# A change to a kernel

A Trainium2 kernel in raw Bass. Each change is traced through the code before it is run; then its result is given, and at the end why.

## The inputs

The reference program's inputs, by name, type and shape:

~~~text
x: float32 [10000, 1024]
src: int32 [5000]
dst: int32 [5000]
L0_gnn_rms_w: float32 [1024]
L0_gnn_W_down: float32 [1024, 256]
L0_gnn_Wl: float32 [256, 256]
L0_gnn_Wr: float32 [256, 256]
L0_gnn_att: float32 [4, 64]
L0_gnn_W_up: float32 [256, 1024]
L0_ffn_w1: float32 [64, 1024]
L0_ffn_b1: float32 [64]
L0_ffn_w2: float32 [1024, 64]
L0_ffn_b2: float32 [1024]
L1_gnn_W: float32 [1024, 1024]
L1_gnn_b: float32 [1024]
L1_ffn_w_gate: int32 [48, 1024]
L1_ffn_w_up: int32 [48, 1024]
L1_ffn_w_down: int32 [1024, 48]
~~~

## The kernel

This version passes the check below. Parts that the changes do not touch are left out, as marked.

~~~python
from contextlib import ExitStack
import concourse.bass as bass
# ... lines 3 to 8 stand in the diff
AX = mybir.AxisListType
RMAX = bass.bass_isa.ReduceOp.absmax
P = 128
N, D, E = 10000, 1024, 5000
HID, HEADS, FFN1, FFN2 = 256, 4, 64, 48
HD = HID // HEADS
KT = D // P
TPB = 4
BLK = TPB * P
NB = -(-N // BLK)
NP = NB * BLK
NT = NP // P
ET = -(-E // P)
EP = ET * P
UPROW = 64
LN_EPS, RMS_EPS, DEN_EPS = 1e-5, 1e-6, 1e-16
SLOPE, QP, MIN_RANGE = 0.2, 127.0, 1e-6
# ... lines 26 to 31 stand in the diff
        self.eng, self.sem, self.base, self.n = eng, sem, base, 0
    def link(self, ins):
        self.n += 1
        ins.then_inc(self.sem, 1)
        self.eng.wait_ge(self.sem, self.base + self.n)
def rsqrt_rest(nc, ch, var, sd, r, tmp):
    ch.link(nc.vector.reciprocal(r, sd))
    ch.link(nc.vector.tensor_tensor(tmp, r, r, ALU.mult))
    ch.link(nc.vector.tensor_tensor(tmp, tmp, var, ALU.mult))
    ch.link(nc.vector.tensor_scalar(tmp, tmp, -0.5, 1.5, ALU.mult, ALU.add))
    ch.link(nc.vector.tensor_tensor(r, r, tmp, ALU.mult))
def build(nc, x, xT, src_row, dst_row, src_col, dst_col, rms_w, W_down, Wl, Wr, att, W_up,
          w1T, b1, w2T, b2, gcnT, gcn_b, w_gateT, w_upT, w_downT, ident_in, out):
    T = nc.dram_tensor("node_rows", [NP, 2 * HID], FP32).ap()
    X1 = nc.dram_tensor("x1_rows", [NP, D], FP32).ap()
    X3 = nc.dram_tensor("x3_rows", [NP, D], FP32).ap()
    HP = nc.dram_tensor("h_rows", [NP, D], FP32).ap()
    DIS_D = nc.dram_tensor("dis_rows", [NP, 1], FP32).ap()
    by_src = [nc.dram_tensor(f"by_src_{n}", [EP, 1], FP32).ap() for n in ("src", "dst")]
# ... lines 51 to 66 stand in the diff
        sbk, _, _ = maker(keep)
        ident = sbk("ident", [P, P])
        identb = sbk("identb", [P, P], BF16)
        dis = sbk("dis", [P, NT])
        e127 = sbk("e127", [P, 1])
        scal = sbk("scal", [P, 16])
        w1q = sbk("w1q", [P, KT, FFN1], BF16)
        w2q = sbk("w2q", [FFN1 + 3, D], BF16)
        b1c = sbk("b1c", [FFN1, 2])
        with ExitStack() as ctx:
            sb, ps, sem = maker(ctx)
# ... lines 78 to 105 left out
            s_w = sem("small_weights")
            s_const = sem("constants")
            s_chain = sem("sort_dve_chain")
# ... lines 109 to 116 left out
            s_sd = sem("degree_sqrt")
# ... lines 118 to 123 left out
            with nc.Block() as block:
                @block.sync
                def _(sp):
                    for s in (s_shift, s_hist):
                        sp.sem_inc(s, LEAD)
# ... lines 129 to 131 left out
                    for dst, s in ((ident[:, :], ident_in), (w2[:, :], w2T), (b2r[:, 0, :], b2), (b1c[:, 0:1], b1)):
                        sp.dma_start(dst, s).then_inc(s_w, 16)
                    sp.dma_start(w1[:, :, :], w1T.rearrange("(k p) h -> p k h", p=P)).then_inc(s_w, 16)
                    sp.wait_ge(s_b2, 1)
                    for k in range(3):
                        sp.dma_start(w2q[FFN1 + k:FFN1 + k + 1, :], b2p[:, k, :]).then_inc(s_b2in, 16)
                    sp.wait_ge(s_b2in, 48)
                    sp.wait_ge(s_dis, 1)
                    with nc.allow_non_contiguous_dma(reason="one value of every node"):
                        sp.dma_start(DIS_D.rearrange("(t p) o -> p (t o)", p=P), dis[:, :]).then_inc(s_end, 16)
                    sp.wait_ge(s_end, 16)
                @block.gpsimd
                def _(pool):
# ... lines 145 to 166 left out
                def _(act):
                    act.wait_ge(s_key, 1)
                    with act.Fori(0, ET) as t:
                        act.wait_ge(s_shift, LEAD + t)
                        nc.scalar.activation(junk_act[:, :], key[1][:, :], ACT.Sign, bias=col[1][:, bass.ds(t, 1)],
                                             scale=-1.0, accum_out=count[1][:, bass.ds(t, 1)]).then_inc(s_sign, 1)
                    act.wait_ge(s_deg, 1)
                    nc.scalar.activation(deg[:, 1, :], deg[:, 0, :], ACT.Sqrt).then_inc(s_sd, 1)
                @block.vector
                def _(dve):
# ... lines 177 to 189 left out
                    nc.vector.tensor_reduce(wmax[0:FFN1, 1:2], w2[:, :], AX.X, ALU.max,
                                            apply_absolute_value=True).then_inc(s_wmax, 1)
# ... lines 192 to 242 left out
                def _(pe):
                    pe.wait_ge(s_const, 7)
                    nc.tensor.matmul(hist[:, :], zero[:, :], zero[:, 0:NT], start=True, stop=False)
                    with pe.Fori(0, ET // 2) as i:
                        for u in range(2):
                            pe.wait_ge(s_hot, i * 2 + u + 1)
                            nc.tensor.matmul(hist[:, :], one_lo[:, u, :], one_hi[:, u, :], start=False,
                                             stop=False).then_inc(s_hist, 1)
                    nc.tensor.matmul(hist[:, :], zero[:, :], zero[:, 0:NT], start=False, stop=True).then_inc(s_hist, 1)
# ... lines 252 to 258 left out
            xb = sb("xb", [P, 2, TPB, D])
            xdT = sb("xdT", [P, 2, 2, BLK])
            lr = sb("lr", [P, 2, TPB, 2 * HID])
            st = sb("st", [P, 2, TPB, 2, 6])
            mv = sb("mv", [P, 2, TPB, 2])
            small = sb("small", [P, 2, 4, TPB])
# ... lines 265 to 389 left out
        with ExitStack() as ctx:
# ... lines 391 to 426 left out
            with nc.Block() as block:
                @block.sync
                def _(sp):
                    for s in (s_lgt, s_lge, s_oe, s_res, s_o):
                        sp.sem_inc(s, LEAD)
                    sp.dma_start(KB[:, :], by_dst[0][:, 0].partition_broadcast(P)).then_inc(s_in, 16)
                    with nc.allow_non_contiguous_dma(reason="one value of every edge"):
                        sp.dma_start(cols[:, 0, :], by_dst[0].rearrange("(t p) o -> p (t o)", p=P)).then_inc(s_in, 16)
                        sp.dma_start(cols[:, 1, :], by_dst[1].rearrange("(t p) o -> p (t o)", p=P)).then_inc(s_in, 16)
                        sp.dma_start(cols[:, 2, 0:ET - 1], by_dst[0][1:EP - P + 1].rearrange(
                            "(t p) o -> p (t o)", p=P)).then_inc(s_in, 16)
                        sp.dma_start(cols[0:P - 1, 2, ET - 1:ET], by_dst[0][EP - P + 1:EP]).then_inc(s_in, 16)
                        sp.dma_start(cols[P - 1:P, 2, ET - 1:ET], by_dst[0][0:1]).then_inc(s_in, 16)
                    sp.dma_start(a_row[:, :], att.partition_broadcast(P)).then_inc(s_in, 16)
# ... lines 441 to 460 left out
                def _(act):
                    for k in range(2):
                        act.wait_ge(s_dif, k + 1)
                        nc.scalar.activation(lg[k][:, :], lg[k][:, :], ACT.Exp).then_inc(s_exp, 1)
                    with act.Fori(0, NE) as i:
                        for s in range(2):
                            act.wait_ge(s_o, LEAD + i * 2 + s + 1)
                            act.wait_ge(s_res, LEAD + i * 2 + s)
                            nc.scalar.activation(OS[:, s, :], p_o[:, s, 0:HID], ACT.Copy).then_inc(s_oe, 1)
                @block.vector
                def _(dve):
# ... lines 472 to 488 left out
                    base = ch.n
                    STEPS = 4
                    with dve.Fori(0, NE) as i:
                        for s in range(2):
# ... lines 493 to 508 left out
                            nc.vector.tensor_reduce(lgc[:, s, :], msg[:, s, :].rearrange("p (a c) -> p a c", c=HD),
                                                    AX.X, ALU.add).then_inc(s_lgc, 1)
# ... lines 511 to 524 left out
                    for k in range(2):
                        nc.vector.tensor_tensor(lg[k][:, :], lg[k][:, :], lg[2][:, :],
                                                ALU.subtract).then_inc(s_dif, 1)
# ... lines 528 to 533 left out
                    dve.sem_inc(s_sc, 1)
# ... lines 535 to 559 left out
                def _(pe):
                    with pe.Fori(0, NE) as i:
                        for s in range(2):
                            pe.wait_ge(s_lgc, i * 2 + s + 1)
                            pe.wait_ge(s_lge, LEAD + i)
                            for k in range(2):
                                last = nc.tensor.transpose(p_lg[:, k, s, :], lgc[:, s, k * HEADS:(k + 1) * HEADS],
                                                           ident[:, :])
                            last.then_inc(s_lgt, 1)
                    pe.wait_ge(s_sc, 1)
                    for t in range(ET):
                        for j, k in enumerate((0, 1, 3)):
                            last = nc.tensor.transpose(p_w[:, j, t * HEADS:(t + 1) * HEADS],
                                                       lg[k][:, t * P:(t + 1) * P], ident[0:HEADS, 0:HEADS])
                    last.then_inc(s_pt, 1)
                    with pe.Fori(0, NE) as i:
                        for s in range(2):
                            t = i * 2 + s
                            pe.wait_ge(s_v, t + 1)
                            nc.tensor.matmul(p_o[:, s, 0:HID], SM[:, s, 0, :],
                                             XS[:, bass.ds(t, 1), :].rearrange("p o c -> p (o c)"),
                                             start=True, stop=False)
# ... lines 582 to 587 stand in the diff
            r1 = sbn("r1", [P, NT])
# ... lines 589 to 605 stand in the diff
            dve.wait_ge(*x_ready(j))
        for h in range(2):
            last = nc.vector.bn_stats(st[:, j, h, :], xs[:, j, h * 512:(h + 1) * 512])
    ch.link(last)
    nc.vector.memset(small[:, 4, :], 0.0)
    for j in range(TPB):
        last = nc.vector.bn_aggr(mv[:, j, :], st[:, j])
    ch.link(last)
    ch.link(nc.vector.tensor_scalar(small[:, 0, :], mv[:, :, 1], LN_EPS, None, ALU.add))
    dve.sem_inc(s_var, 1)
    ch.link(nc.vector.tensor_scalar(small[:, 3, :], mv[:, :, 0], -1.0, None, ALU.mult))
# ... lines 617 to 625 stand in the diff
    x1 = sb("x1_mix", [P, 2, TPB, D])
    gap = sb("gap", [P, 2, D])
    st = sb("st_mix", [P, TPB, 2, 6])
    mv = sb("mv_mix", [P, TPB, 2])
    small = sb("small_mix", [P, 5, TPB])
# ... lines 631 to 636 stand in the diff
    s_g_free = sem("g_used")
    s_x_free = sem("mix_x_used")
    s_t = sem("g_turned")
    s_te = sem("g_copied")
    s_p = sem("update_in_psum")
    s_x1 = sem("x1_ready")
    s_var = sem("mix_var")
    s_sd = sem("mix_sd")
    s_mean = sem("mix_mean")
    s_gap = sem("gap_ready")
    s_far = sem("gap_used")
    s_out = [sem(f"x1_stored{s}") for s in range(2)]
    with nc.Block() as block:
        @block.sync
        def _(sp):
# ... lines 652 to 657 stand in the diff
                    sp.wait_ge(s_g_free, b + 1)
# ... lines 659 to 664 stand in the diff
            pe.sem_inc(s_g_free, 2)
            with pe.Fori(0, NB // 2) as i:
                for s in range(2):
                    b = i * 2 + s
                    pe.wait_ge(s_g[s], i * 16 + 16)
                    pe.wait_ge(s_te, LEAD + b * 2)
                    for m in range(2):
                        for j in range(TPB):
                            last = nc.tensor.transpose(p_t[:, m, j * P:(j + 1) * P], g[:, s, j, m * P:(m + 1) * P],
                                                       ident[:, :])
                        last.then_inc(s_t, 1)
                    pe.wait_ge(s_te, LEAD + b * 2 + 2)
# ... lines 677 to 686 left out
        def _(act):
            with act.Fori(0, NB // 2) as i:
                for s in range(2):
                    b = i * 2 + s
                    for m in range(2):
                        act.wait_ge(s_t, b * 2 + m + 1)
                        nc.scalar.activation(gT[:, s, m, :], p_t[:, m, :], ACT.Copy).then_inc(s_te, 1)
                    act.sem_inc(s_g_free, 1)
                    act.wait_ge(s_x1, LEAD + b * TPB + TPB)
                    act.dma_start(rows(X1, i, s, D), x1[:, s]).then_inc(s_out[s], 16)
                    act.wait_ge(s_var, b + 1)
                    nc.scalar.activation(small[:, 1, :], small[:, 0, :], ACT.Sqrt).then_inc(s_sd, 1)
                    act.wait_ge(s_mean, b + 1)
                    for j in range(TPB):
                        t = b * TPB + j
                        act.wait_ge(s_far, LEAD + t - 1) if j > 1 else (act.wait_ge(s_far, LEAD + b * TPB) if j == 0 else None)
                        nc.scalar.activation(gap[:, j % 2, :], x1[:, s, j, :], ACT.Abs,
                                             bias=small[:, 3, j:j + 1]).then_inc(s_gap, 1)
            for s in range(2):
                act.wait_ge(s_out[s], LEAD + NB // 2 * 16)
# ... lines 707 to 717 stand in the diff
                        dve.wait_ge(s_p, b * TPB + j + 1)
                        nc.vector.tensor_tensor(x1[:, s, j, :], p_x[:, j % 2, :], xb[:, s, j, :],
                                                ALU.add).then_inc(s_x1, 1)
                    dve.wait_ge(s_x1, LEAD + b * TPB + TPB)
                    dve.sem_inc(s_x_free, 1)
                    block_stats(nc, ch, x1[:, s], st, mv, small, s_var, s_sd, b + 1, dve)
                    ch.link(nc.vector.tensor_copy(r1[:, bass.ds(b * TPB, TPB)], small[:, 2, :]))
                    ch.link(nc.vector.tensor_copy(mean1[:, bass.ds(b * TPB, TPB)], small[:, 3, :]))
                    dve.sem_inc(s_mean, 1)
                    for j in range(TPB):
                        dve.wait_ge(s_gap, b * TPB + j + 1)
                        nc.vector.tensor_reduce(far1[:, bass.ds(b * TPB + j, 1)], gap[:, j % 2, :], AX.X,
                                                ALU.max).then_inc(s_far, 1)
                    assert ch.n == STEPS, ch.n
def quant1(nc, made, rows, X1, identb, w1q, b1c, scal, mean1, r1, far1, hT, hmax):
    sb, ps, sem = made
# ... lines 734 to 736 left out
    xb = sb("xb_q", [P, 2, TPB, D])
    y = sb("y_q", [P, 2, D])
    yq = sb("yq", [P, 2, D], BF16)
    yT = sb("yT_q", [P, 2, KT, BLK], BF16)
    p_t = ps("p_t_q", [P, 2, D], BF16)
    p_h = ps("p_h_q", [P, 2, BLK])
    s_chain = sem("quant_chain")
# ... lines 744 to 746 left out
    s_x = [sem(f"q_x1_loaded{s}") for s in range(2)]
    s_x_free = sem("q_x1_used")
    s_y = sem("scaled")
    s_yq = sem("rounded")
    s_t = sem("q_turned")
    s_te = sem("q_copied")
    s_h = sem("h_in_psum")
    s_hg = sem("h_gelu")
    s_hmax = sem("h_max")
    with nc.Block() as block:
        @block.sync
        def _(sp):
            for s in (s_yq, s_te, s_t, s_hg):
                sp.sem_inc(s, LEAD)
            with sp.Fori(0, NB // 2) as i:
                for s in range(2):
                    sp.wait_ge(s_x_free, (i * 2 + s) * TPB + TPB)
                    sp.dma_start(xb[:, s], rows(X1, i, s, D)).then_inc(s_x[s], 16)
        @block.gpsimd
        def _(pool):
            pool.wait_ge(s_top, 1)
            nc.gpsimd.partition_all_reduce(top[:, :], top[:, :], P, RMAX).then_inc(s_topall, 1)
        @block.scalar
        def _(act):
            act.sem_inc(s_x_free, 2 * TPB)
            act.wait_ge(s_sc, 1)
            with act.Fori(0, NB // 2) as i:
                for s in range(2):
                    b = i * 2 + s
                    act.wait_ge(s_x[s], i * 16 + 16)
                    for j in range(TPB):
                        t = b * TPB + j
                        act.wait_ge(s_yq, LEAD + t)
                        nc.scalar.activation(y[:, j % 2, :], xb[:, s, j, :], ACT.Identity,
                                             bias=c[:, bass.ds(t, 1)], scale=a[:, bass.ds(t, 1)]).then_inc(s_y, 1)
                        if j > 0:
                            act.wait_ge(s_t, LEAD + t)
                            nc.scalar.activation(yT[:, s, :, (j - 1) * P:j * P],
                                                 p_t[:, (j - 1) % 2, :].rearrange("p (k n) -> p k n", k=KT),
                                                 ACT.Copy).then_inc(s_te, 1)
                    act.wait_ge(s_t, LEAD + b * TPB + TPB)
                    nc.scalar.activation(yT[:, s, :, 3 * P:4 * P], p_t[:, 1, :].rearrange("p (k n) -> p k n", k=KT),
                                         ACT.Copy).then_inc(s_te, 1)
                    act.wait_ge(s_y, b * TPB + TPB)
                    act.sem_inc(s_x_free, TPB)
                    act.wait_ge(s_h, b + 1)
                    nc.scalar.activation(hT[:, bass.ds(b * BLK, BLK)], p_h[0:FFN1, s, :], ACT.Gelu,
                                         bias=b1c[:, 1:2], scale=scal[0:FFN1, 5:6]).then_inc(s_hg, 1)
        @block.vector
        def _(dve):
            ch = Chain(dve, s_chain)
            ch.link(nc.vector.tensor_tensor(a[:, :], far1[:, :], r1[:, :], ALU.mult))
            nc.vector.tensor_reduce(top[:, :], a[:, :], AX.X, ALU.max).then_inc(s_top, 1)
# ... lines 800 to 807 left out
            dve.sem_inc(s_sc, 1)
            base = ch.n
            with dve.Fori(0, NB // 2) as i:
                for s in range(2):
                    b = i * 2 + s
                    for j in range(TPB):
                        t = b * TPB + j
                        ch = Chain(dve, s_chain, t + base)
                        dve.wait_ge(s_y, t + 1)
                        dve.wait_ge(s_t, LEAD + t)
                        ch.link(nc.vector.tensor_scalar(yq[:, j % 2, :], y[:, j % 2, :], MAGIC, -MAGIC, ALU.add, ALU.add))
                        dve.sem_inc(s_yq, 1)
                    dve.wait_ge(s_hg, LEAD + b + 1)
                    nc.vector.tensor_reduce(hmax[0:FFN1, bass.ds(b, 1)], hT[:, bass.ds(b * BLK, BLK)], AX.X, ALU.max,
                                            apply_absolute_value=True).then_inc(s_hmax, 1)
            dve.wait_ge(s_hmax, NB)
            nc.vector.tensor_reduce(hmax[0:FFN1, NB - 1:NB], hT[:, (NB - 1) * BLK:N], AX.X, ALU.max,
                                    apply_absolute_value=True)
        @block.tensor
        def _(pe):
            with pe.Fori(0, NB // 2) as i:
                for s in range(2):
                    b = i * 2 + s
                    for j in range(TPB):
                        t = b * TPB + j
                        pe.wait_ge(s_yq, LEAD + t + 1)
                        pe.wait_ge(s_te, LEAD + t)
                        for k in range(KT):
                            last = nc.tensor.transpose(p_t[:, j % 2, k * P:(k + 1) * P],
                                                       yq[:, j % 2, k * P:(k + 1) * P], identb[:, :])
                        last.then_inc(s_t, 1)
                    pe.wait_ge(s_te, LEAD + b * TPB + TPB)
                    pe.wait_ge(s_hg, LEAD + b)
                    for k in range(KT):
# ... lines 842 to 867 stand in the diff
    s_top = sem("hmax_ready")
# ... lines 869 to 876 stand in the diff
    s_sd = sem("c_sd")
# ... lines 878 to 903 stand in the diff
            pool.wait_ge(s_top, 1)
# ... lines 905 to 968 stand in the diff
            ch = Chain(dve, s_chain)
            nc.vector.tensor_reduce(top[:, :], hmax[:, :], AX.X, ALU.max).then_inc(s_top, 1)
            dve.wait_ge(s_topall, 1)
# ... lines 972 to 1006 stand in the diff
    cols = sb("cols_e", [P, 4, ET])
    prev = sb("prev_e", [P, 1 + ET])
    idx = sb("idx_e", [P, 3, ET], I32)
    de = sb("dis_e", [P, ET])
# ... lines 1011 to 1016 left out
    s_chain = sem("e_chain")
# ... lines 1018 to 1025 left out
    with nc.Block() as block:
        @block.sync
        def _(sp):
            for s in (s_oe, s_res):
                sp.sem_inc(s, LEAD)
            sp.dma_start(KB[:, :], by_src[0][:, 0].partition_broadcast(P)).then_inc(s_in, 16)
            with nc.allow_non_contiguous_dma(reason="one value of every edge"):
                sp.dma_start(cols[:, 0, :], by_src[0].rearrange("(t p) o -> p (t o)", p=P)).then_inc(s_in, 16)
                sp.dma_start(cols[:, 1, :], by_src[1].rearrange("(t p) o -> p (t o)", p=P)).then_inc(s_in, 16)
                sp.dma_start(cols[:, 2, 0:ET - 1], by_src[0][1:EP - P + 1].rearrange(
                    "(t p) o -> p (t o)", p=P)).then_inc(s_in, 16)
                sp.dma_start(cols[0:P - 1, 2, ET - 1:ET], by_src[0][EP - P + 1:EP]).then_inc(s_in, 16)
                sp.dma_start(cols[P - 1:P, 2, ET - 1:ET], by_src[0][0:1]).then_inc(s_in, 16)
        @block.gpsimd
        def _(pool):
# ... lines 1041 to 1066 left out
        def _(dve):
# ... lines 1068 to 1078 left out
            dve.sem_inc(s_idx, 1)
# ... lines 1080 to 1085 left out
            with dve.Fori(0, ET // 4) as i:
                for s in range(4):
# ... lines 1088 to 1091 left out
                    nc.vector.scalar_tensor_tensor(X[:, s, :], OS[:, s % 2, :], de[:, bass.ds(t, 1)], X[:, s, :],
                                                   ALU.mult, ALU.add).then_inc(s_res, 1)
        @block.scalar
        def _(act):
            with act.Fori(0, ET // 4) as i:
                for s in range(4):
                    t = i * 4 + s
                    act.wait_ge(s_o, t + 1)
                    act.wait_ge(s_res, LEAD + t)
                    nc.scalar.activation(OS[:, s % 2, :], p_o[:, s % 2, :], ACT.Copy).then_inc(s_oe, 1)
        @block.tensor
        def _(pe):
            pe.wait_ge(s_idx, 1)
            with pe.Fori(0, ET // 4) as i:
                for s in range(4):
                    t = i * 4 + s
                    pe.wait_ge(s_sm, t + 1)
                    pe.wait_ge(s_g[s], i * 32 + 32)
                    pe.wait_ge(s_oe, LEAD + t)
                    for h in range(2):
                        c = slice(h * 512, (h + 1) * 512)
                        nc.tensor.matmul(p_o[:, s % 2, c], SM[:, s % 2, 0, :], H[:, s, c], start=True, stop=False)
                        last = nc.tensor.matmul(p_o[:, s % 2, c], SM[:, s % 2, 1, :], OS[:, 1 - s % 2, c],
                                                start=False, stop=True)
                    last.then_inc(s_o, 1)
def gated(nc, made, rows, X3, w_gateT, w_upT, w_downT, ident, out):
    sb, ps, sem = made
# ... lines 1119 to 1123 left out
    xb = sb("xb_g", [P, 3, TPB, D])
    y = sb("y_g", [P, 2, D])
    yT = sb("yT_g", [P, KT, BLK])
    hh = sb("hh_g", [FFN2, 2, BLK])
    st = sb("st_g", [P, TPB, 2, 6])
    mv = sb("mv_g", [P, TPB, 2])
    small = sb("small_g", [P, 5, TPB])
    p_t = ps("p_t_g", [P, D])
    p_g = ps("p_g", [P, 2, BLK])
    p_o = ps("p_o_g", [P, 2, D])
    s_w = sem("gated_weights")
    s_wz = sem("gated_zeros")
    s_wf = sem("gated_weights_ready")
    s_chain = sem("gated_chain")
    s_x = [sem(f"g_x3_loaded{s}") for s in range(2)]
    s_out = [sem(f"out_stored{s}") for s in range(2)]
    s_var = sem("g_var")
    s_sd = sem("g_sd")
    s_mean = sem("g_mean")
    s_y = sem("g_normed")
    s_t = sem("g_y_turned")
    s_te = sem("g_y_copied")
# ... lines 1146 to 1149 left out
    s_fin = sem("g_out_ready")
    with nc.Block() as block:
        @block.sync
        def _(sp):
            for s in (*s_out, s_te, s_hh, s_fin, s_t, s_gu):
                sp.sem_inc(s, LEAD)
            sp.wait_ge(s_wz, 1)
            sp.dma_start(wi[:, :, 0:FFN2], w_gateT.rearrange("(k p) h -> p k h", p=P)).then_inc(s_w, 16)
            sp.dma_start(wi[:, :, UPROW:M], w_upT.rearrange("(k p) h -> p k h", p=P)).then_inc(s_w, 16)
            sp.dma_start(di[:, :], w_downT).then_inc(s_w, 16)
            with sp.Fori(0, NB // 2) as i:
                for s in range(2):
                    sp.wait_ge(s_out[s], LEAD + i * 16)
                    sp.dma_start(xb[:, s], rows(X3, i, s, D)).then_inc(s_x[s], 16)
        @block.gpsimd
        def _(pool):
            nc.gpsimd.memset(wi[:, :, :], 0).then_inc(s_wz, 1)
# ... lines 1167 to 1285 left out
~~~

## The check

Each version is built for the chip and then run in the instruction-level simulator with its race detector on. The run must end, and the outputs must be finite and agree with the reference within bounds. A version can fail by a data race, a semaphore race, a deadlock, NaN or inf, wrong values, a read of memory that it has not written, or a refusal by the build. The simulator fills memory that was never written with NaN and refuses most reads of bytes that still belong to an earlier tile.

## Change 1, to the kernel above

~~~diff
--- before.py
+++ after.py
@@ -3,6 +3,7 @@
 from concourse import mybir
 FP32 = mybir.dt.float32
 BF16 = mybir.dt.bfloat16
+FP16 = mybir.dt.float16
 I32 = mybir.dt.int32
 ALU = mybir.AluOpType
 ACT = mybir.ActivationFunctionType
@@ -26,6 +27,7 @@
 MAGIC = 1.5 * 2.0 ** 23
 SKIP = float(2 ** 20)
 FAR = -1.0e30
+YSCALE, WMAX = 2.0 ** 10, 2.0 ** 12
 LEAD = 16
 class Chain:
     def __init__(self, eng, sem, base=0):
@@ -51,16 +53,24 @@
     by_dst = [nc.dram_tensor(f"by_dst_{n}", [EP, 1], FP32).ap() for n in ("dst", "src")]
     T_half = T.rearrange("n (h c) -> (n h) c", h=2)
     keep = ExitStack()
-    n_sem = [0]
+    used = []
     def maker(ctx):
         def sb(name, shape, dt=FP32):
             return ctx.enter_context(nc.sbuf_tensor(name, shape, dt))
         def ps(name, shape, dt=FP32):
             return ctx.enter_context(nc.psum_tensor(name, shape, dt))
         def sem(name):
-            n_sem[0] += 1
-            return ctx.enter_context(nc.semaphore(name))
+            used.append(ctx.enter_context(nc.semaphore(name)))
+            return used[-1]
         return sb, ps, sem
+    def clear_used():
+        with nc.Block() as block:
+            @block.sync
+            def _(sp):
+                numbers = sorted(s.num for s in used)
+                assert numbers == list(range(numbers[0], numbers[-1] + 1))
+                sp.sem_clear(range(numbers[0], numbers[-1] + 1))
+        used.clear()
     def rows(ap, i, b, width):
         return ap[bass.ds(i * (2 * BLK) + b * BLK, BLK), 0:width].rearrange("(j p) d -> p j d", p=P)
     with keep:
@@ -582,6 +592,7 @@
                             pe.wait_ge(s_oe, LEAD + t)
                             nc.tensor.matmul(p_o[:, s, 0:HID], SM[:, s, 1, :], OS[:, 1 - s, :],
                                              start=False, stop=True).then_inc(s_o, 1)
+        clear_used()
         with ExitStack() as node_ctx:
             sbn, _, _ = maker(node_ctx)
             mean1 = sbn("mean1", [P, NT])
@@ -589,17 +600,19 @@
             far1 = sbn("far1", [P, NT])
             hT = sbn("hT", [FFN1, NP])
             hmax = sbn("hmax", [P, NB])
+            whi = sbn("whi", [P, KT, D], FP16)
+            wlo = sbn("wlo", [P, KT, D], FP16)
+            gscale = sbn("gscale", [P, 2])
             with ExitStack() as ctx:
-                mix(nc, maker(ctx), rows, T, x, X1, W_up, ident, mean1, r1, far1)
+                mix(nc, maker(ctx), rows, T, x, X1, W_up, gcnT, whi, wlo, gscale, ident, mean1, r1, far1)
             with ExitStack() as ctx:
                 quant1(nc, maker(ctx), rows, X1, identb, w1q, b1c, scal, mean1, r1, far1, hT, hmax)
             with ExitStack() as ctx:
-                conv(nc, maker(ctx), rows, X1, X3, HP, gcnT, gcn_b, w2q, ident, dis, scal, hT, hmax)
+                conv(nc, maker(ctx), rows, X1, X3, HP, gcn_b, whi, wlo, gscale, w2q, ident, dis, scal, hT, hmax)
         with ExitStack() as ctx:
             edges(nc, maker(ctx), X3, HP, DIS_D, by_src, e127)
         with ExitStack() as ctx:
             gated(nc, maker(ctx), rows, X3, w_gateT, w_upT, w_downT, ident, out)
-    return n_sem
 def block_stats(nc, ch, xs, st, mv, small, s_var, s_sd, want, dve, x_ready=None):
     for j in range(TPB):
         if x_ready is not None:
@@ -617,9 +630,11 @@
     dve.wait_ge(s_sd, want)
     rsqrt_rest(nc, ch, small[:, 0, :], small[:, 1, :], small[:, 2, :], small[:, 4, :])
 STAT_STEPS = 9
-def mix(nc, made, rows, T, x, X1, W_up, ident, mean1, r1, far1):
+def mix(nc, made, rows, T, x, X1, W_up, gcnT, whi, wlo, gscale, ident, mean1, r1, far1):
     sb, ps, sem = made
     wu = sb("wu", [P, 2, D])
+    wst = sb("wst", [P, KT, D])
+    wtop = sb("wtop", [P, 1])
     g = sb("g", [P, 2, TPB, HID])
     gT = sb("gT", [P, 2, 2, BLK])
     xb = sb("xb_mix", [P, 2, TPB, D])
@@ -631,6 +646,11 @@
     p_t = ps("p_t_mix", [P, 2, BLK])
     p_x = ps("p_x_mix", [P, 2, D])
     s_w = sem("mix_weights")
+    s_gw = sem("gcn_weights")
+    s_gtop = sem("gcn_top")
+    s_gall = sem("gcn_top_all")
+    s_gsc = sem("gcn_scale")
+    s_pool = sem("gcn_split")
     s_chain = sem("mix_chain")
     s_g = [sem(f"g_loaded{s}") for s in range(2)]
     s_x = [sem(f"mix_x_loaded{s}") for s in range(2)]
@@ -652,6 +672,7 @@
             for s in (s_te, s_far, s_x1, *s_out):
                 sp.sem_inc(s, LEAD)
             sp.dma_start(wu[:, :, :], W_up.rearrange("(k p) n -> p k n", p=P)).then_inc(s_w, 16)
+            sp.dma_start(wst[:, :, :], gcnT.rearrange("(k p) n -> p k n", p=P)).then_inc(s_gw, 16)
             with sp.Fori(0, NB // 2) as i:
                 for s in range(2):
                     b = i * 2 + s
@@ -659,6 +680,19 @@
                     sp.dma_start(g[:, s], rows(T, i, s, HID)).then_inc(s_g[s], 16)
                     sp.wait_ge(s_x_free, b + 1)
                     sp.dma_start(xb[:, s], rows(x, i, s, D)).then_inc(s_x[s], 16)
+        @block.gpsimd
+        def _(pool):
+            pool.wait_ge(s_gtop, 1)
+            nc.gpsimd.partition_all_reduce(wtop[:, :], wtop[:, :], P, RMAX).then_inc(s_gall, 1)
+            pool.wait_ge(s_gsc, 1)
+            for k in range(KT):
+                nc.gpsimd.tensor_scalar(wst[:, k, :], wst[:, k, :], gscale[:, 0:1], 1.0, ALU.mult,
+                                        ALU.mult).then_inc(s_pool, 1)
+                pool.wait_ge(s_pool, 3 * k + 1)
+                nc.gpsimd.tensor_copy(whi[:, k, :], wst[:, k, :]).then_inc(s_pool, 1)
+                pool.wait_ge(s_pool, 3 * k + 2)
+                nc.gpsimd.tensor_tensor(wlo[:, k, :], wst[:, k, :], whi[:, k, :], ALU.subtract).then_inc(s_pool, 1)
+            pool.wait_ge(s_pool, 3 * KT)
         @block.tensor
         def _(pe):
             pe.wait_ge(s_w, 16)
@@ -707,11 +741,21 @@
         @block.vector
         def _(dve):
             dve.sem_inc(s_x_free, 2)
+            ch = Chain(dve, s_chain)
+            dve.wait_ge(s_gw, 16)
+            nc.vector.tensor_reduce(wtop[:, :], wst[:, :, :], AX.XY, ALU.max,
+                                    apply_absolute_value=True).then_inc(s_gtop, 1)
+            dve.wait_ge(s_gall, 1)
+            ch.link(nc.vector.tensor_scalar(wtop[:, :], wtop[:, :], 1e-30, 1.0 / WMAX, ALU.max, ALU.mult))
+            ch.link(nc.vector.reciprocal(gscale[:, 0:1], wtop[:, :]))
+            ch.link(nc.vector.tensor_scalar(gscale[:, 1:2], wtop[:, :], 1.0 / YSCALE, None, ALU.mult))
+            dve.sem_inc(s_gsc, 1)
+            base = ch.n
             STEPS = STAT_STEPS + 2
             with dve.Fori(0, NB // 2) as i:
                 for s in range(2):
                     b = i * 2 + s
-                    ch = Chain(dve, s_chain, b * STEPS)
+                    ch = Chain(dve, s_chain, b * STEPS + base)
                     dve.wait_ge(s_x[s], i * 16 + 16)
                     dve.wait_ge(s_out[s], LEAD + i * 16)
                     for j in range(TPB):
@@ -842,26 +886,25 @@
                         last = nc.tensor.matmul(p_h[0:FFN1, s, :], w1q[:, k, :], yT[:, s, k, :], start=(k == 0),
                                                 stop=(k == KT - 1))
                     last.then_inc(s_h, 1)
-def conv(nc, made, rows, X1, X3, HP, gcnT, gcn_b, w2q, ident, dis, scal, hT, hmax):
+def conv(nc, made, rows, X1, X3, HP, gcn_b, whi, wlo, gscale, w2q, ident, dis, scal, hT, hmax):
     sb, ps, sem = made
-    w = sb("w_gcn", [P, KT, D])
     brow = sb("b_gcn", [P, D])
     top = sb("top_c", [P, 1])
     hs = sb("hs", [FFN1, BLK])
     hq = sb("hq", [FFN1 + 3, 2, BLK], BF16)
     ones = sb("ones3", [3, BLK], BF16)
     xb = sb("xb_c", [P, 2, TPB, D])
-    ub = sb("ub_c", [P, 2, D])
     y = sb("y_c", [P, 2, D])
-    yT = sb("yT_c", [P, 2, D])
-    hb = sb("hb_c", [P, 4, D])
+    yhi = sb("yhi", [P, 2, D], FP16)
+    ylo = sb("ylo", [P, 2, D], FP16)
+    hb = sb("hb_c", [P, TPB, D])
     st = sb("st_c", [P, TPB, 2, 6])
     mv = sb("mv_c", [P, TPB, 2])
-    small = sb("small_c", [P, 5, TPB])
+    small = sb("small_c", [P, 2, 5, TPB])
     p_u = ps("p_u", [P, D])
     p_t = ps("p_t_c", [P, D])
     p_h = ps("p_h_c", [P, 2, D])
-    s_w = sem("conv_weights")
+    s_w = sem("conv_bias")
     s_ones = sem("conv_ones")
     s_onesin = sem("conv_ones_in")
     s_chain = sem("conv_chain")
@@ -869,8 +912,9 @@
     s_topall = sem("hmax_all")
     s_x = [sem(f"c_x1_loaded{s}") for s in range(2)]
     s_x3 = [sem(f"x3_stored{s}") for s in range(2)]
-    s_hp = [sem(f"h_stored{s}") for s in range(4)]
+    s_hp = [sem(f"h_stored{s}") for s in range(TPB)]
     s_hq = sem("hq_ready")
+    s_hqc = sem("hq_scaled")
     s_u = sem("ffn_in_psum")
     s_x2 = sem("x2_ready")
     s_var = sem("c_var")
@@ -878,26 +922,43 @@
     s_mean = sem("c_mean")
     s_y = sem("c_normed")
     s_t = sem("c_turned")
-    s_te = sem("c_copied")
+    s_hi = sem("c_high_ready")
+    s_lo = sem("c_low_ready")
     s_h = sem("c_h_in_psum")
     s_hb = sem("c_bias_added")
     s_hd = sem("c_h_scaled")
     s_fin = sem("x3_ready")
+    leads = (s_x2, s_hq, s_hqc, s_hi, s_lo, s_hb, s_h, s_t, *s_x3, *s_hp)
+    PAIRS = NB // 2
+    CHAIN = STAT_STEPS + 1
+    def run(eng, part):
+        with eng.Fori(0, PAIRS - 1) as i:
+            part(i, 0, True, True)
+            part(i, 1, True, True)
+        part(PAIRS - 1, 0, True, False)
+        part(PAIRS - 1, 1, False, False)
     with nc.Block() as block:
         @block.sync
         def _(sp):
-            for s in (*s_x3, s_x2, s_te, s_hb, s_t, s_h, *s_hp):
+            for s in leads:
                 sp.sem_inc(s, LEAD)
-            sp.dma_start(w[:, :, :], gcnT.rearrange("(k p) n -> p k n", p=P)).then_inc(s_w, 16)
             sp.dma_start(brow[:, :], gcn_b.partition_broadcast(P)).then_inc(s_w, 16)
+            sp.dma_start(xb[:, 0], rows(X1, 0, 0, D)).then_inc(s_x[0], 16)
             sp.wait_ge(s_ones, 1)
             for s in range(2):
                 sp.dma_start(hq[FFN1:FFN1 + 3, s, :], ones[:, :]).then_inc(s_onesin, 16)
-            with sp.Fori(0, NB // 2) as i:
-                for s in range(2):
-                    b = i * 2 + s
-                    sp.wait_ge(s_x3[s], LEAD + i * 16)
-                    sp.dma_start(xb[:, s], rows(X1, i, s, D)).then_inc(s_x[s], 16)
+            def part(i, s, front, _):
+                b = i * 2 + s
+                if front:
+                    sp.wait_ge(s_x3[1 - s], LEAD + (i + s) * 16 * TPB)
+                    sp.dma_start(xb[:, 1 - s], rows(X1, i + s, 1 - s, D)).then_inc(s_x[1 - s], 16)
+                for j in range(TPB):
+                    t = b * TPB + j
+                    sp.wait_ge(s_fin, t + 1)
+                    sp.dma_start(X3[bass.ds(t * P, P), :], xb[:, s, j, :]).then_inc(s_x3[s], 16)
+            run(sp, part)
+            for s in range(2):
+                sp.wait_ge(s_x3[s], LEAD + PAIRS * 16 * TPB)
         @block.gpsimd
         def _(pool):
             nc.gpsimd.memset(ones[:, :], 1.0).then_inc(s_ones, 1)
@@ -905,64 +966,82 @@
             nc.gpsimd.partition_all_reduce(top[:, :], top[:, :], P, RMAX).then_inc(s_topall, 1)
         @block.tensor
         def _(pe):
-            pe.wait_ge(s_w, 32)
+            def ffn(bb, slot, j):
+                pe.wait_ge(s_hq, LEAD + bb + 1)
+                pe.wait_ge(s_x2, LEAD + bb * TPB + j)
+                for h in range(2):
+                    last = nc.tensor.matmul(p_u[:, h * 512:(h + 1) * 512], hq[:, slot, j * P:(j + 1) * P],
+                                            w2q[:, h * 512:(h + 1) * 512], start=True, stop=True)
+                last.then_inc(s_u, 1)
+            def turn(t, u):
+                pe.wait_ge(s_y, t + 1)
+                pe.wait_ge(s_lo, LEAD + t)
+                for k in range(KT):
+                    last = nc.tensor.transpose(p_t[:, k * P:(k + 1) * P], y[:, u, k * P:(k + 1) * P], ident[:, :])
+                last.then_inc(s_t, 1)
+            def product(u, h):
+                c = slice(h * 512, (h + 1) * 512)
+                for n, (yy, ww) in enumerate(((yhi, whi), (yhi, wlo), (ylo, whi))):
+                    for k in range(KT):
+                        last = nc.tensor.matmul(p_h[:, u, c], yy[:, u, k * P:(k + 1) * P], ww[:, k, c],
+                                                start=(n == 0 and k == 0), stop=(n == 2 and k == KT - 1))
+                return last
             pe.wait_ge(s_onesin, 32)
-            with pe.Fori(0, NB // 2) as i:
-                for s in range(2):
-                    b = i * 2 + s
-                    pe.wait_ge(s_hq, b + 1)
-                    for j in range(TPB):
-                        pe.wait_ge(s_x2, LEAD + b * TPB + j)
-                        for h in range(2):
-                            last = nc.tensor.matmul(p_u[:, h * 512:(h + 1) * 512], hq[:, s, j * P:(j + 1) * P],
-                                                    w2q[:, h * 512:(h + 1) * 512], start=True, stop=True)
-                        last.then_inc(s_u, 1)
-                    for j in range(TPB):
-                        t = b * TPB + j
-                        pe.wait_ge(s_y, t + 1)
-                        pe.wait_ge(s_te, LEAD + t)
-                        for k in range(KT):
-                            last = nc.tensor.transpose(p_t[:, k * P:(k + 1) * P], y[:, j % 2, k * P:(k + 1) * P],
-                                                       ident[:, :])
-                        last.then_inc(s_t, 1)
-                        pe.wait_ge(s_te, LEAD + t + 1)
-                        if j == 0:
-                            pe.wait_ge(s_hb, LEAD + b * TPB)
-                        elif j > 1:
-                            pe.wait_ge(s_hb, LEAD + t - 1)
-                        for h in range(2):
-                            for k in range(KT):
-                                last = nc.tensor.matmul(p_h[:, j % 2, h * 512:(h + 1) * 512],
-                                                        yT[:, j % 2, k * P:(k + 1) * P],
-                                                        w[:, k, h * 512:(h + 1) * 512], start=(k == 0),
-                                                        stop=(k == KT - 1))
-                        last.then_inc(s_h, 1)
+            for j in range(TPB):
+                ffn(0, 0, j)
+            turn(0, 0)
+            def part(i, s, front, _):
+                b = i * 2 + s
+                for j in range(TPB):
+                    t = b * TPB + j
+                    if front and j in (1, 2):
+                        ffn(b + 1, 1 - s, 2 * j - 1)
+                    if j < TPB - 1 or front:
+                        turn(t + 1, (j + 1) % 2)
+                    pe.wait_ge(s_lo, LEAD + t + 1)
+                    pe.wait_ge(s_hb, LEAD + t - 1)
+                    product(j % 2, 0)
+                    if front and j in (0, 1):
+                        ffn(b + 1, 1 - s, 2 * j)
+                    product(j % 2, 1).then_inc(s_h, 1)
+            run(pe, part)
         @block.scalar
         def _(act):
-            with act.Fori(0, NB // 2) as i:
-                for s in range(2):
-                    b = i * 2 + s
-                    act.wait_ge(s_var, b + 1)
-                    nc.scalar.activation(small[:, 1, :], small[:, 0, :], ACT.Sqrt).then_inc(s_sd, 1)
-                    act.wait_ge(s_mean, b + 1)
-                    for j in range(TPB):
-                        t = b * TPB + j
-                        act.wait_ge(s_t, LEAD + t)
-                        nc.scalar.activation(y[:, j % 2, :], xb[:, s, j, :], ACT.Identity, bias=small[:, 3, j:j + 1],
-                                             scale=small[:, 2, j:j + 1]).then_inc(s_y, 1)
-                        act.wait_ge(s_t, LEAD + t + 1)
-                        act.wait_ge(s_h, LEAD + t)
-                        nc.scalar.activation(yT[:, j % 2, :], p_t[:, :], ACT.Copy).then_inc(s_te, 1)
-                        act.wait_ge(s_hb, LEAD + t + 1)
-                        nc.scalar.activation(hb[:, j, :], hb[:, j, :], ACT.Copy,
-                                             scale=dis[:, bass.ds(t, 1)]).then_inc(s_hd, 1)
-                        act.wait_ge(s_hd, t + 1)
-                        act.dma_start(HP[bass.ds(t * P, P), :], hb[:, j, :]).then_inc(s_hp[j], 16)
-                    act.wait_ge(s_fin, b * TPB + TPB)
-                    act.dma_start(rows(X3, i, s, D), xb[:, s]).then_inc(s_x3[s], 16)
-            for s in range(2):
-                act.wait_ge(s_x3[s], LEAD + NB // 2 * 16)
-            for j in range(4):
+            def deviation(bb, slot):
+                act.wait_ge(s_var, bb + 1)
+                nc.scalar.activation(small[:, slot, 1, :], small[:, slot, 0, :], ACT.Sqrt).then_inc(s_sd, 1)
+            def norm(bb, slot, j):
+                act.wait_ge(s_mean, bb + 1)
+                act.wait_ge(s_t, LEAD + bb * TPB + j - 1)
+                nc.scalar.activation(y[:, j % 2, :], xb[:, slot, j, :], ACT.Identity, bias=small[:, slot, 3, j:j + 1],
+                                     scale=small[:, slot, 2, j:j + 1]).then_inc(s_y, 1)
+            def high(t, u):
+                act.wait_ge(s_t, LEAD + t + 1)
+                act.wait_ge(s_h, LEAD + t - 1)
+                nc.scalar.activation(yhi[:, u, :], p_t[:, :], ACT.Copy).then_inc(s_hi, 1)
+            deviation(0, 0)
+            norm(0, 0, 0)
+            norm(0, 0, 1)
+            high(0, 0)
+            def part(i, s, front, _):
+                b = i * 2 + s
+                for j in range(TPB):
+                    t = b * TPB + j
+                    if j < TPB - 1 or front:
+                        high(t + 1, (j + 1) % 2)
+                    if j < 2:
+                        norm(b, s, j + 2)
+                    elif front:
+                        if j == 2:
+                            deviation(b + 1, 1 - s)
+                        norm(b + 1, 1 - s, j - 2)
+                    act.wait_ge(s_hb, LEAD + t + 1)
+                    nc.scalar.activation(hb[:, j, :], hb[:, j, :], ACT.Copy,
+                                         scale=dis[:, bass.ds(t, 1)]).then_inc(s_hd, 1)
+                    act.wait_ge(s_hd, t + 1)
+                    act.dma_start(HP[bass.ds(t * P, P), :], hb[:, j, :]).then_inc(s_hp[j], 16)
+            run(act, part)
+            for j in range(TPB):
                 act.wait_ge(s_hp[j], LEAD + NB * 16)
         @block.vector
         def _(dve):
@@ -972,35 +1051,70 @@
             ch.link(nc.vector.tensor_scalar(scal[:, 7:8], top[:, :], MIN_RANGE, 1.0 / QP, ALU.max, ALU.mult))
             ch.link(nc.vector.tensor_tensor(scal[:, 8:9], scal[:, 7:8], scal[:, 1:2], ALU.mult))
             ch.link(nc.vector.reciprocal(scal[:, 9:10], scal[:, 7:8]))
-            dve.wait_ge(s_w, 32)
             base = ch.n
-            STEPS = STAT_STEPS + 3
-            with dve.Fori(0, NB // 2) as i:
-                for s in range(2):
-                    b = i * 2 + s
-                    ch = Chain(dve, s_chain, b * STEPS + base)
-                    ch.link(nc.vector.tensor_scalar(hs[:, :], hT[:, bass.ds(b * BLK, BLK)], scal[0:FFN1, 9:10], MAGIC,
-                                                    ALU.mult, ALU.add))
-                    ch.link(nc.vector.tensor_scalar(hq[0:FFN1, s, :], hs[:, :], -MAGIC, None, ALU.add))
-                    dve.sem_inc(s_hq, 1)
-                    dve.wait_ge(s_x[s], i * 16 + 16)
-                    for j in range(TPB):
-                        dve.wait_ge(s_u, b * TPB + j + 1)
-                        nc.vector.scalar_tensor_tensor(xb[:, s, j, :], p_u[:, :], scal[:, 8:9], xb[:, s, j, :],
-                                                       ALU.mult, ALU.add).then_inc(s_x2, 1)
-                    dve.wait_ge(s_x2, LEAD + b * TPB + TPB)
-                    block_stats(nc, ch, xb[:, s], st, mv, small, s_var, s_sd, b + 1, dve)
-                    ch.link(nc.vector.tensor_tensor(small[:, 3, :], small[:, 3, :], small[:, 2, :], ALU.mult))
-                    dve.sem_inc(s_mean, 1)
-                    for j in range(TPB):
-                        t = b * TPB + j
-                        dve.wait_ge(s_h, LEAD + t + 1)
-                        dve.wait_ge(s_hp[j], LEAD + b * 16)
-                        nc.vector.tensor_tensor(hb[:, j, :], p_h[:, j % 2, :], brow[:, :], ALU.add).then_inc(s_hb, 1)
-                        dve.wait_ge(s_hd, t + 1)
-                        nc.vector.scalar_tensor_tensor(xb[:, s, j, :], hb[:, j, :], dis[:, bass.ds(t, 1)],
-                                                       xb[:, s, j, :], ALU.mult, ALU.add).then_inc(s_fin, 1)
-                    assert ch.n == STEPS, ch.n
+            def quantise(bb, slot):
+                dve.wait_ge(s_hq, LEAD + bb)
+                nc.vector.tensor_scalar(hs[:, :], hT[:, bass.ds(bb * BLK, BLK)], scal[0:FFN1, 9:10], MAGIC,
+                                        ALU.mult, ALU.add).then_inc(s_hqc, 1)
+                dve.wait_ge(s_hqc, LEAD + bb + 1)
+                nc.vector.tensor_scalar(hq[0:FFN1, slot, :], hs[:, :], -MAGIC, None, ALU.add).then_inc(s_hq, 1)
+            def second(bb, slot, js, n):
+                if n == 0:
+                    dve.wait_ge(s_x[slot], s_x_count(bb, slot))
+                for j in js:
+                    dve.wait_ge(s_u, bb * TPB + j + 1)
+                    nc.vector.scalar_tensor_tensor(xb[:, slot, j, :], p_u[:, :], scal[:, 8:9], xb[:, slot, j, :],
+                                                   ALU.mult, ALU.add).then_inc(s_x2, 1)
+                    dve.wait_ge(s_x2, LEAD + bb * TPB + j + 1)
+                    for h in range(2):
+                        last = nc.vector.bn_stats(st[:, j, h, :], xb[:, slot, j, h * 512:(h + 1) * 512])
+                return last
+            def s_x_count(bb, slot):
+                return (bb - slot) * 8 + 16
+            def moments(bb, slot, last):
+                ch = Chain(dve, s_chain, bb * CHAIN + base)
+                sm = small[:, slot]
+                ch.link(last)
+                nc.vector.memset(sm[:, 4, :], 0.0)
+                for j in range(TPB):
+                    last = nc.vector.bn_aggr(mv[:, j, :], st[:, j])
+                ch.link(last)
+                ch.link(nc.vector.tensor_scalar(sm[:, 0, :], mv[:, :, 1], LN_EPS, None, ALU.add))
+                dve.sem_inc(s_var, 1)
+                ch.link(nc.vector.tensor_scalar(sm[:, 3, :], mv[:, :, 0], -YSCALE, None, ALU.mult))
+                dve.wait_ge(s_sd, bb + 1)
+                rsqrt_rest(nc, ch, sm[:, 0, :], sm[:, 1, :], sm[:, 2, :], sm[:, 4, :])
+                ch.link(nc.vector.tensor_tensor(sm[:, 3, :], sm[:, 3, :], sm[:, 2, :], ALU.mult))
+                nc.vector.tensor_scalar(sm[:, 2, :], sm[:, 2, :], YSCALE, None, ALU.mult).then_inc(s_mean, 1)
+                assert ch.n == CHAIN, ch.n
+            def low(t, u):
+                dve.wait_ge(s_hi, LEAD + t + 1)
+                nc.vector.tensor_tensor(ylo[:, u, :], p_t[:, :], yhi[:, u, :], ALU.subtract).then_inc(s_lo, 1)
+            quantise(0, 0)
+            quantise(1, 1)
+            moments(0, 0, second(0, 0, range(TPB), 0))
+            low(0, 0)
+            dve.wait_ge(s_w, 16)
+            def part(i, s, front, more):
+                b = i * 2 + s
+                for j in range(TPB):
+                    t = b * TPB + j
+                    if j < TPB - 1 or front:
+                        low(t + 1, (j + 1) % 2)
+                    if front and j < TPB - 1:
+                        last = second(b + 1, 1 - s, ((0,), (1, 2), (3,))[j], j)
+                        if j == 2:
+                            moments(b + 1, 1 - s, last)
+                    if more and j == TPB - 1:
+                        quantise(b + 2, s)
+                    dve.wait_ge(s_h, LEAD + t + 1)
+                    dve.wait_ge(s_hp[j], LEAD + b * 16)
+                    nc.vector.scalar_tensor_tensor(hb[:, j, :], p_h[:, j % 2, :], gscale[:, 1:2], brow[:, :],
+                                                   ALU.mult, ALU.add).then_inc(s_hb, 1)
+                    dve.wait_ge(s_hd, t + 1)
+                    nc.vector.scalar_tensor_tensor(xb[:, s, j, :], hb[:, j, :], dis[:, bass.ds(t, 1)],
+                                                   xb[:, s, j, :], ALU.mult, ALU.add).then_inc(s_fin, 1)
+            run(dve, part)
 def edges(nc, made, X3, HP, DIS_D, by_src, e127):
     sb, ps, sem = made
     KB = sb("KB_e", [P, EP])
~~~

### Trace

1. Hunks, in order.
 - FP16 name; YSCALE = 1024, WMAX = 4096.
 - `n_sem` becomes the list `used`; `clear_used()` clears a contiguous semaphore range in its own Block, and is called before the node phases.
 - New node buffers `whi`, `wlo`, `gscale`, passed to mix and conv.
 - mix: `wst`, `wtop`, five semaphores, a gcnT load, a GpSimd split, a DVE scale prologue, Chain base shifted.
 - conv: `w`, `ub`, `yT` go; `yhi`, `ylo`, two-slot `small`, `s_hqc`, `s_hi`, `s_lo` come; loops are pipelined over 9 trips plus two peeled parts; X3 stores move to SP, one per tile.

2. Space in mix, in bytes per partition (NB=20, NP=10240, NT=80).
 - keep: 512+256+320+4+64+1024+2048+8 = 4236.
 - node: 3·320+40960+80+16384+16384+8 = 74776.
 - mix: 8192+32768+4+8192+8192+32768+32768+8192+192+32+80 = 131380.
 - Total 210392. The Trainium skill's SBUF page gives about 208 KiB usable, 212992. The roughly 2,400 bytes left cover rounding of the few small tensors. conv is near 75 KB over the same base and fits. PSUM in conv: p_u 2 banks, p_t 2, p_h 4, exactly 8.

3. Does `clear_used` race? It stands between Blocks, after earlier phases, and SP alone clears. The kernel already reuses SBUF across Blocks, so it rests on Blocks separating engines. Whether numbers are contiguous, and whether every earlier DMA increment is awaited, depends on the allocator and on left-out lines. No printed line shows a late increment. Left open as a small risk.

4. mix weight split. SP loads `wst` with `s_gw` 16; DVE waits 16, reduces |wst| to `wtop`, increments `s_gtop`; GpSimd reduces across partitions, increments `s_gall`; DVE then writes wtop = max/4096, gscale0 = 4096/max, gscale1 = max/(4096·1024), each linked, then `s_gsc`. Pool waits for it, so wst, wtop and gscale are ordered. At k=0 the waits are 1 and 2, at k=7 they are 22 and 23; each equals all increments issued so far, so none can be met early. The last wait, 24, covers wlo. All operands are SBUF, legal for GpSimd. `base` = 3, and `b * STEPS + base` with the old 11 links keeps the chain right.

5. Can fp16 overflow? Weights reach 4096. A normalised row of 1024 values is below 32 in magnitude, times 1024 gives below 32768, under 65504. `sm[:, 3]` = −1024·mean·r uses the unscaled r, then `sm[:, 2]` becomes 1024·r. hi·hi + hi·lo + lo·hi, rescaled by gscale1, restores y·w with a tiny dropped lo·lo term.

6. Leads. SP adds 16 to every lead. act's first `s_t` wait is 15, met only by the lead; `s_hi` precedes `s_h` and `s_t` in the list. `s_hqc` differs: DVE waits `s_hq` ≥ 16, which SP raises before `s_hqc`, so DVE's +1 on `s_hqc` is unordered with SP's +16. Can a wait be met wrongly? The first wait is 17, needing both increments in either order; the second is 18. No wait has a choice of increments.

7. DVE, PE and act prologue. quantise(0), quantise(1); PE ffn(0,0,j) waits hq 17 and x2 16+j; DVE second raises x2 to 20. moments(0) sets s_var 1, act Sqrt s_sd 1, then s_mean 1. norm 0 waits s_t 15, norm 1 waits 16. turn(0) needs y 1, lo 16; high(0) needs s_t 17; low(0) needs hi 17. Each producer runs before its consumer.

8. Part b=0. j=0: turn(1) needs y 2, lo 17; product half 0; ffn(1,1,0) needs hq 18, x2 20, all met; half 1 makes s_h 17. DVE: low(1), second j0 needs `s_x[1]` 16, s_u 5; then s_h 17. j=1: ffn 1 needs x2 21; ffn 2 needs x2 22, which DVE gives after s_u 6, before it waits for s_h. DVE's low(2) first needs hi 19, and act reaches high(2) after hb 17. j=2: ffn 3 needs 23; moments(1) waits s_sd 2, and act does deviation before its own hb wait. j=3: turn(4) needs y 5, supplied by norm(1,1,0) at j=2; low(4) needs hi 21, whose s_h wait is 19. No cycle.

9. Middle and last trips. i=8, s=1 is b=17: quantise(19), load and ffn of 18. Peeled part(9,0) is b=18, loads and prepares 19, no quantise. Part b=19 has front False: turns stop at t=79, norms at j=3. Quantises cover 0 to 19 once each.

10. Is a ring slot rewritten early?
 - y: norm(t) waits s_t 16+t−1, so turn(t−2) is done.
 - yhi: high(t) waits s_h 16+t−1, so product(t−2) is done; low(t) follows high(t), which protects ylo.
 - p_t: turn(t) waits lo 16+t, and low follows high by `s_hi`, so ACT and DVE never share its banks at once.
 - p_h: product(t) waits hb 16+t−1, so the read of t−2 is over. p_u: x2 guards it.
 - hq: quantise(b+2) follows DVE's s_u waits for block b.
 - hs: the `s_hq` wait at LEAD+bb covers the earlier read.
 The PSUM page's bank × quadrant rule is met.

11. xb and stores. The load of b+1 waits `s_x3[1 - s]` at 16+(i+s)·64: b=0 wants 16, b=1 wants 80, four stores of block 0; b=18 wants 16+9·64. `s_x_count` gives 16, 16, 32, 32. SP issues stores on s_fin t+1. fin(t) overwrites xb after s_hd t+1, and act's norm of that tile came earlier; the PSUM page calls the ScalarE queue strict FIFO. The DMA page's warning about shared semaphores in flight closes because waits take the full sum. SP ends at 16+640, act at 16+320.

12. Chain and statistics. Links in moments: 1+1+1+1+5+1 = 10 = CHAIN. bn_stats of j waits its x2; st is rewritten only after the linked bn_aggr. `small[:, slot]` is rewritten at block b+1, after norms of b−1, whose later s_hd DVE has awaited.

13. Operands and removed waits. `low` takes one PSUM input and one fp16 SBUF input; the hb instruction takes one PSUM input and one float32 SBUF input. product starts each half with n=0,k=0 and stops at n=2,k=7; ffn between the halves writes other banks. PE's `s_w` wait served `w`, now gone; DVE waits 16 for brow before its first use. whi and wlo come from the mix Block.

14. Weighing. No printed line gives a certain fault. The riskiest new access is the load into `xb[:, 1 - s]`, closed by `sp.wait_ge(s_x3[1 - s], LEAD + (i + s) * 16 * TPB)`. What remains is `clear_used` with its number assertion, the unordered but harmless `s_hqc` lead, and the tight SBUF total. The forecast is a pass.

Verdict before the run: it passes the check (chance of passing: 77 in 100).

### Result

The version passed the check.

## Why change 1 passed

A near version failed with a data race:

~~~text
RaceCondition: Single-core race (core 0)
WRITE(hs) without proper synchronization with prior op READ(hs) which is DVE instruction #1937, but this WRITE is only synchronized with DVE instructions through #1936.
Prior Instruction I-5047 : DVE TensorScalarPtr wait:S[hq_scaled]>=17 out=[dt.bfloat16@hq_set:[[1024, 64], [1, 512]]] in=[dt.float32@hs_set:[[512, 64], [1, 512]], -12582912] op0=AluOpType.add reverse0=False op1=AluOpType.bypass reverse1=False apply_transpose=False is_tensor_scalar_addr=False is_scalar_tensor_tensor=False is_tensor_tensor_scan=False negate_second_output=False  update:S[hq_ready]++1
[cut]
~~~

From that version to this one (the hunks that bear on the fault; 4 others are left out):

~~~diff
--- before.py
+++ after.py
@@ -921,5 +929,5 @@
     s_hd = sem("c_h_scaled")
     s_fin = sem("x3_ready")
-    leads = (s_x2, s_hqc, s_hi, s_lo, s_hb, s_h, s_t, *s_x3, *s_hp)
+    leads = (s_x2, s_hq, s_hqc, s_hi, s_lo, s_hb, s_h, s_t, *s_x3, *s_hp)
     PAIRS = NB // 2
     CHAIN = STAT_STEPS + 1
@@ -960,5 +968,5 @@
         def _(pe):
             def ffn(bb, slot, j):
-                pe.wait_ge(s_hq, bb + 1)
+                pe.wait_ge(s_hq, LEAD + bb + 1)
                 pe.wait_ge(s_x2, LEAD + bb * TPB + j)
                 for h in range(2):
@@ -1046,5 +1054,5 @@
             base = ch.n
             def quantise(bb, slot):
-                dve.wait_ge(s_hqc, LEAD + bb)
+                dve.wait_ge(s_hq, LEAD + bb)
                 nc.vector.tensor_scalar(hs[:, :], hT[:, bass.ds(bb * BLK, BLK)], scal[0:FFN1, 9:10], MAGIC,
                                         ALU.mult, ALU.add).then_inc(s_hqc, 1)
~~~

The most fragile place is the single scratch buffer `hs`. Each `quantise` writes it and then reads it to form `hq`, and the prologue runs `quantise(0, 0)` and `quantise(1, 1)` back to back. The second write must wait for the first read.

In this version `dve.wait_ge(s_hq, LEAD + bb)` asks for 17 at bb=1. Only the lead of 16 plus the increment on the instruction that reads `hs` and writes `hq` gives 17.

The near version waited on `s_hqc` at `LEAD + bb`. That 17 comes from the instruction that writes `hs`, so nothing covered the read. The message says this: the prior READ(hs) is I-5047, which waits `hq_scaled` >= 17 and updates `hq_ready`, while the new WRITE is synchronised only through #1936, one short of #1937. The pair is printed; that it is `quantise(0, 0)` against `quantise(1, 1)` is likely, from the value 17.

The rule that decides the case fits the message: even on one engine, DVE here, a write needs a wait or an explicit drain that covers the earlier read. Adding `s_hq` to `leads` gives bb=0 its 16, and `pe.wait_ge(s_hq, LEAD + bb + 1)` moves the PE wait by the same lead. The simulator pass proves nothing about a chip run; not run.

The trace in hindsight. The forecast was right. Step 10 decided it: "the `s_hq` wait at LEAD+bb covers the earlier read" is the very line that the near version lacked, though step 14 ranked the `xb` load as riskier. The recount agrees: 210392 bytes in mix, 8 PSUM banks in conv, 10 links in `moments`, quantises 0 to 19 once each, final store counts 16+640 and 16+320. The pass settles, for the checker, the doubts left in steps 3, 6 and 14: the number assertion in `clear_used`, the `s_hqc` lead and the SBUF space. Step 3 rested on left-out lines and on Blocks separating the engines.

To carry over. When a pipelining change issues a write-then-read pair on one scratch buffer back to back, check that the next write waits for a count that covers the read, here on the semaphore that the read increments, and not only the earlier write, and that a lead added to that semaphore is carried into every other wait on it.
